# A change to a kernel

A Trainium2 kernel in raw Bass. Each change is traced through the code before it is run; then its result is given, and at the end why.

## The inputs

From the reference program:

~~~python
kernel_name = 'mk_adaln_d4_jaxref_r8_67c218'
~~~

The reference program's inputs, by name, type and shape:

~~~text
L0_attn_u: float32 [1, 2048, 128]
L0_attn_W_in: float32 [128, 2320]
L0_attn_conv_w: float32 [256, 4]
L0_attn_conv_b: float32 [256]
L0_attn_delta_param: float32 [16]
L0_attn_W_gate: float32 [128, 256]
L0_attn_norm_w: float32 [256]
L0_attn_W_out: float32 [256, 128]
L0_ffn_Wg: float32 [8, 128]
L0_ffn_W1: float32 [8, 512, 128]
L0_ffn_b1: float32 [8, 512]
L0_ffn_W2: float32 [8, 128, 512]
L0_ffn_b2: float32 [8, 128]
L0_c: float32 [1, 128]
L0_wmod: float32 [128, 768]
L1_attn_W_write: float32 [128, 128]
L1_attn_W_read: float32 [128, 128]
L1_attn_decay: float32 []
L1_attn_log_alpha: float32 []
L1_ffn_ln_g: float32 [128]
L1_ffn_ln_b: float32 [128]
L1_ffn_bn_g: float32 [128]
L1_ffn_bn_b: float32 [128]
L1_ffn_bn_mean: float32 [128]
L1_ffn_bn_var: float32 [128]
L1_ffn_Wr: float32 [128, 8]
L1_ffn_br: float32 [8]
L1_ffn_W_down: float32 [8, 128, 64]
L1_ffn_b_down: float32 [8, 64]
L1_ffn_W_up: float32 [8, 64, 128]
L1_ffn_b_up: float32 [8, 128]
L1_c: float32 [1, 128]
L1_wmod: float32 [128, 768]
L2_attn_Wq: float32 [8, 128, 128]
L2_attn_bq: float32 [8, 128]
L2_attn_Wk: float32 [8, 128, 128]
L2_attn_bk: float32 [8, 128]
L2_attn_Wv: float32 [8, 128, 128]
L2_attn_bv: float32 [8, 128]
L2_attn_Wo: float32 [8, 128, 128]
L2_attn_bo: float32 [8, 128]
L2_attn_ln1_s: float32 [8, 128]
L2_attn_ln1_b: float32 [8, 128]
L2_attn_Wf1: float32 [8, 128, 512]
L2_attn_bf1: float32 [8, 512]
L2_attn_Wf2: float32 [8, 512, 128]
L2_attn_bf2: float32 [8, 128]
L2_attn_ln2_s: float32 [8, 128]
L2_attn_ln2_b: float32 [8, 128]
L2_ffn_w_gate: float32 [352, 128]
L2_ffn_w_up: float32 [352, 128]
L2_ffn_w_down: float32 [128, 352]
L2_c: float32 [1, 128]
L2_wmod: float32 [128, 768]
L3_attn_W_in: float32 [128, 256]
L3_attn_W_xproj: float32 [128, 128]
L3_attn_W_dt: float32 [64, 128]
L3_attn_b_dt: float32 [128]
L3_attn_W_out: float32 [128, 128]
L3_attn_b_out: float32 [128]
L3_attn_W_res: float32 [128, 32]
L3_attn_A_log: float32 [16]
L3_ffn_gate_w: float32 [16, 128]
L3_ffn_gate_bias: float32 [16]
L3_ffn_Wg: float32 [16, 64, 128]
L3_ffn_Wu: float32 [16, 64, 128]
L3_ffn_Wd: float32 [16, 128, 64]
L3_ffn_Ws_g: float32 [128, 128]
L3_ffn_Ws_u: float32 [128, 128]
L3_ffn_Ws_d: float32 [128, 128]
L3_c: float32 [1, 128]
L3_wmod: float32 [128, 768]
~~~

## The kernel

This version passes the check below. Parts that the changes do not touch are left out, as marked.

~~~python
from contextlib import ExitStack
import numpy as np
import concourse.bass as bass
from concourse import mybir
P = 128
T = 2048
CH = 512
NCH = T // CH
NT = T // P
ALU = mybir.AluOpType
ACT = mybir.ActivationFunctionType
F32 = mybir.dt.float32
AX_X = mybir.AxisListType.X
AX_XY = mybir.AxisListType.XY
class Stage:
# ... lines 16 to 24 left out
    def sb(self, name, *shape):
        return self.ctx.enter_context(self.nc.sbuf_tensor(f"{self.name}_{name}", list(shape), F32))
    def ps(self, name, *shape):
        return self.ctx.enter_context(self.nc.psum_tensor(f"{self.name}_{name}", list(shape), F32))
# ... lines 29 to 45 left out
def over(ap, n, axis=1):
    shape = list(ap.shape)
    return ap.unsqueeze(axis).broadcast_to(shape[:axis] + [n] + shape[axis:])
# ... lines 49 to 77 left out
class Constants:
    def __init__(self, tile):
# ... lines 80 to 85 left out
        self.mean, self.ident, self.upto, self.before, self.bits = (q[n] for n in "mean ident upto before bits".split())
        self.head, self.sel8 = q["head"], q["sel8"]
        self.sel_pair, self.rank, self.eps32, self.h0 = (q[n] for n in "sel_pair rank eps32 h0".split())
# ... lines 89 to 104 left out
def stage_modulation(nc, c, conds, wmods, mod):
    with Stage(nc, "mod") as st:
# ... lines 107 to 112 left out
        ps = st.ps("ps", P, 512)
        loaded, silu, done, step = st.sem("loaded"), st.sem("silu"), st.sem("done"), st.sem("step")
        with nc.Block() as block:
# ... lines 116 to 122 left out
            def _(act):
                act.wait_ge(loaded, 16 * 8)
                nc.scalar.activation(ex[:], cond[:], ACT.Exp, scale=-1.0).then_inc(silu, 1)
            @block.vector
            def _(dve):
# ... lines 128 to 133 left out
                chain.link(nc.vector.tensor_copy(mod[:].rearrange("p l k -> p (l k)"), ps[:, 0:24]))
# ... lines 135 to 144 left out
            def _(pe):
                pe.wait_ge(silu, 2)
                for layer in range(4):
                    for k in range(6):
                        last = nc.tensor.matmul(ps[:, layer * 6 + k:layer * 6 + k + 1], w[:, layer, k * P:(k + 1) * P],
                                                act_c[:, layer:layer + 1], start=True, stop=True)
                last.then_inc(done, 1)
def stage_norm(nc, c, name, x, out, gain, shift, eps):
    with Stage(nc, name) as st:
        sq = st.sb("sq", P, T)
        var, root, r2, ve, rstd = [st.sb(n, P, NT) for n in "var root r2 ve rstd".split()]
        mean = [st.ps(f"mean{j}", P, CH) for j in range(NCH)]
        p_var = st.ps("p_var", P, NT)
        p_r = [st.ps(f"p_r{b}", P, CH) for b in range(3)]
        mean_done, centered, squared, var_done, var_read, log_done, root_done, step, rstd_done, spread, scaled = [
            st.sem(n) for n in ("mean_done centered squared var_done var_read log_done root_done step rstd_done "
                                "spread scaled").split()]
        with nc.Block() as block:
# ... lines 163 to 181 left out
            def _(act):
# ... lines 183 to 187 left out
                nc.scalar.activation(root[:], var[:], ACT.Ln).then_inc(log_done, 1)
                act.wait_ge(log_done, 1)
                nc.scalar.activation(root[:], root[:], ACT.Exp, scale=-0.5).then_inc(root_done, 1)
# ... lines 191 to 211 left out
def stage_conv(nc, c, h, w_x, conv_w, conv_b, xc):
    with Stage(nc, "conv") as st:
        pad = st.sb("pad", P, 2, T + 3)
        acc = st.sb("acc", P, 2, T)
        ps = [st.ps(f"ps{j}", P, CH) for j in range(2 * NCH)]
        zeroed, projected, copied, step, summed = [st.sem(n) for n in "zeroed projected copied step summed".split()]
        with nc.Block() as block:
            @block.tensor
            def _(pe):
                for k in range(2):
                    for j in range(NCH):
                        nc.tensor.matmul(ps[k * NCH + j][:], w_x[:, k * P:(k + 1) * P], h[:, ch(j)],
                                         start=True, stop=True).then_inc(projected, 1)
            @block.scalar
            def _(act):
                for k in range(2):
                    for j in range(NCH):
                        act.wait_ge(projected, k * NCH + j + 1)
                        nc.scalar.activation(pad[:, k, 3 + j * CH:3 + (j + 1) * CH], ps[k * NCH + j][:],
# ... lines 231 to 255 left out
def stage_ssm(nc, c, x, h, xc, w_b, w_c, w_dt, w_gate, w_out, delta, gate):
    with Stage(nc, "ssm") as st:
# ... lines 258 to 266 left out
        z, za, sp_in, sa, se, la, scol, slast, we, es, el = [
            st.sb(n, P, HEADS) for n in "z za sp_in sa se la scol slast we es el".split()]
# ... lines 269 to 283 left out
        hc_ready, x_ready, proj, evac, z_ready, sp_a, sp_e, sp_l, dve_step, gate_exp = [
            st.sem(n) for n in "hc_ready x_ready proj evac z_ready sp_a sp_e sp_l dve_step gate_exp".split()]
        scol_done, srow_done, score_done, diff_done, dec_done, mix_done, scol_read, last_read = [
            st.sem(n) for n in "scol_done srow_done score_done diff_done dec_done mix_done scol_read last_read".split()]
        expd, xw_ready, inter_done, state_done, y_done, act_step, normed, rstd_done = [
            st.sem(n) for n in "expd xw_ready inter_done state_done y_done act_step normed rstd_done".split()]
        gate_copied = st.sem("gate_copied")
        mask_done, carry_done = st.sem("mask_done"), st.sem("carry_done")
        y_scaled, turned, turned_read, out_done = [st.sem(n) for n in "y_scaled turned turned_read out_done".split()]
        with nc.Fori(0, NT) as i:
            tok = bass.ds(i * P, P)
            with ExitStack() as banks, nc.Block() as block:
# ... lines 296 to 321 left out
                def _(act):
                    act.wait_ge(gate_copied, 1)
                    nc.scalar.activation(gt[:], gt[:], ACT.Exp, scale=-1.0).then_inc(gate_exp, 1)
                    act.wait_ge(sp_a, 1)
                    nc.scalar.activation(se[:], sa[:], ACT.Exp, scale=-1.0).then_inc(sp_e, 1)
                    act.wait_ge(sp_e, 1)
                    nc.scalar.activation(se[:], se[:], ACT.Ln, bias=c.col("one")).then_inc(sp_l, 1)
# ... lines 329 to 359 left out
            with ExitStack() as banks, nc.Block() as block:
# ... lines 361 to 414 left out
                def _(act):
                    for q in range(4):
                        act.wait_ge(diff_done, q + 1)
                        nc.scalar.activation(dec[:, 4 * q:4 * q + 4], dec[:, 4 * q:4 * q + 4], ACT.Exp).then_inc(dec_done, 1)
                    act.wait_ge(scol_read, 1)
                    nc.scalar.activation(es[:], scol[:], ACT.Exp).then_inc(expd, 1)
                    act.wait_ge(last_read, 4)
                    nc.scalar.activation(el[:], slast[:], ACT.Exp).then_inc(expd, 1)
                    act.wait_ge(last_read, 5)
                    nc.scalar.activation(we[:], we[:], ACT.Exp).then_inc(expd, 1)
# ... lines 425 to 427 left out
                    nc.scalar.activation(rstd[:], ms[:], ACT.Ln, scale=1.0 / 256, bias=c.col("rms_eps")).then_inc(act_step, 1)
                    act.wait_ge(act_step, 2)
                    nc.scalar.activation(rstd[:], rstd[:], ACT.Exp, scale=-0.5).then_inc(rstd_done, 1)
                @block.vector
                def _(dve):
# ... lines 433 to 443 left out
                    def mix(q):
                        g = dec[:, 4 * q:4 * q + 4]
                        dve.wait_ge(dec_done, q + 1)
                        nc.vector.tensor_tensor(g, g, over(c.upto, 4), ALU.mult).then_inc(mask_done, 1)
# ... lines 448 to 474 left out
                    nc.vector.tensor_tensor(carry[:].rearrange("p (q n) -> p q n", q=8),
                                            p_st[:, 0:256].rearrange("p (q n) -> p q n", q=8), over(c.head, 8),
# ... lines 477 to 527 left out
def stage_route(nc, c, name, h, w_router, n, weights, cwt):
    with Stage(nc, name) as st:
        logits = st.sb("logits", P, NT, n)
        cw = st.sb("cw", P, NT, n)
        done, step, weighed, turned = [st.sem(k) for k in "done step weighed turned".split()]
        p_l = st.ps("p_l", P, NT, n)
        p_t = [st.ps(f"p_t{j}", n, CH) for j in range(NCH)]
# ... lines 535 to 558 left out
def weights_top2(nc, st, c, logits, cw):
    code, hot1, hot2, left = [st.sb(k, P, NT, 8) for k in "code hot1 hot2 left".split()]
    m1, m2, place, e2, den = [st.sb(k, P, NT) for k in "m1 m2 place e2 den".split()]
    gap_ready, exp_ready = st.sem("gap_ready"), st.sem("exp_ready")
    wide8 = lambda t: t[:].unsqueeze(2).broadcast_to([P, NT, 8])
    def act_program(act):
        act.wait_ge(gap_ready, 1)
        nc.scalar.activation(e2[:], e2[:], ACT.Exp).then_inc(exp_ready, 1)
    def dve_program(dve, chain):
# ... lines 568 to 573 left out
        chain.link(nc.vector.tensor_scalar(den[:], e2[:], 1.0, None, ALU.add))
        chain.link(nc.vector.reciprocal(den[:], den[:]))
        chain.link(nc.vector.tensor_tensor(hot2[:], hot2[:], wide8(e2), ALU.mult))
        chain.link(nc.vector.tensor_tensor(hot1[:], hot1[:], hot2[:], ALU.add))
        return nc.vector.tensor_tensor(cw[:], hot1[:], wide8(den), ALU.mult)
    return dve_program, act_program
def stage_experts_gelu(nc, c, x, h, cwt, w1, b1, w2, b2, gate):
    E, K = 8, 4
    units = [(e, k) for e in range(E) for k in range(K)]
    with Stage(nc, "eg") as st:
        act_out = [st.sb(f"act{b}", P, CH) for b in range(2)]
        mixed = [st.sb(f"mixed{b}", P, CH) for b in range(2)]
        p_h = [st.ps(f"p_h{b}", P, CH) for b in range(3)]
        p_w = [st.ps(f"p_w{b}", P, CH) for b in range(2)]
        p_o = st.ps("p_o", P, CH)
        hidden, weight, activated, scaled, summed = [st.sem(n) for n in "hidden weight activated scaled summed".split()]
        with nc.Fori(0, NCH) as j:
            tok = bass.ds(j * CH, CH)
            with nc.Block() as block:
                @block.tensor
                def _(pe):
                    def up(u):
# ... lines 596 to 598 left out
                        nc.tensor.matmul(p_h[u % 3][:], w1[:, e, k * P:(k + 1) * P], h[:, tok],
# ... lines 600 to 634 left out
def weights_grouped(nc, st, c, logits, cw):
    code, scores, biased, hot, left, taken = [st.sb(k, P, NT, 16) for k in "code scores biased hot left taken".split()]
# ... lines 637 to 643 left out
    m, place, total = [st.sb(k, P, NT) for k in "m place total".split()]
# ... lines 645 to 647 left out
    def act_program(act):
        act.wait_ge(asked, 1)
        nc.scalar.activation(scores[:], logits[:], ACT.Exp, scale=-1.0).then_inc(exp_ready, 1)
    def groups(t):
        return t[:].rearrange("p t (g e) -> p (t g) e", g=4)
    def dve_program(dve, chain):
# ... lines 654 to 659 left out
        chain.link(nc.vector.tensor_tensor(biased[:], scores[:], over(bias[:], NT), ALU.add))
# ... lines 661 to 683 left out
def stage_experts_swiglu(nc, c, x, h, cwt, w_g, w_u, w_d, gate):
    U = 9
    with Stage(nc, "es") as st:
        sg = [st.sb(f"sg{b}", P, CH) for b in range(2)]
        mixed = [st.sb(f"mixed{b}", P, CH) for b in range(2)]
        p_g, p_u = [[st.ps(f"p_{n}{b}", P, CH) for b in range(2)] for n in "gu"]
        p_w = [st.ps(f"p_w{b}", P, CH) for b in range(2)]
        p_o = st.ps("p_o", P, CH)
        gates, ups, weight, activated, gated, scaled, summed = [
            st.sem(n) for n in "gates ups weight activated gated scaled summed".split()]
# ... lines 694 to 743 left out
def layer0_experts(nc, c, a, mod, x, h):
    m = mod[:, 0]
    stage_norm(nc, c, "n0b", x, h, m[:, 4:5], m[:, 3:4], 1e-5)
    with Stage(nc, "l0f") as st:
        w1 = st.sb("w1", P, 8, 512)
# ... lines 749 to 753 left out
        load(nc, [(w_router[:], a["L0_ffn_Wg"]), (b1[:], a["L0_ffn_b1"]), (w1[:], a["L0_ffn_W1"]),
                  (w2[:], a["L0_ffn_W2"]), (b2[:], a["L0_ffn_b2"])], "l0f_load")
        stage_route(nc, c, "r0", h, w_router[:], 8, weights_top2, cwt)
        stage_experts_gelu(nc, c, x, h, cwt, w1, b1, w2, b2, m[:, 5:6])
# ... lines 758 to 775 left out
def stage_memory(nc, c, x, hp, w_write, w_read, decay, log_alpha, gate):
    with Stage(nc, "mem") as st:
# ... lines 778 to 785 left out
        rt, wt, wtok, v, vg, rg, sc, reads, tmp = [st.sb(n, P, P) for n in "rt wt wtok v vg rg sc reads tmp".split()]
        p_v, p_wt, p_s, p_r, p_m, p_o = [st.ps(f"p_{n}", P, P) for n in "v wt s r m o".split()]
        gamma_made, step = st.sem("gamma_made"), st.sem("step")
        with nc.Block() as block:
            @block.scalar
            def _(act):
                nc.scalar.activation(alpha[:], log_alpha, ACT.Sigmoid)
                nc.scalar.activation(alpha_inv[:], log_alpha, ACT.Sigmoid, scale=-1.0)
# ... lines 794 to 811 left out
        taken, projected, v_read, turned_read, scored, weighed, r_scaled, read_done, reads_copied, mem_done, out_done, mixed = [
            st.sem(n) for n in ("taken projected v_read turned_read scored weighed r_scaled read_done reads_copied "
                                "mem_done out_done mixed").split()]
        with nc.Fori(0, NT) as i:
            tok = bass.ds(i * P, P)
            with nc.Block() as block:
                @block.tensor
                def _(pe):
# ... lines 820 to 824 left out
                    nc.tensor.matmul(p_r[:], memory[:], rg[:], start=True, stop=False)
# ... lines 826 to 841 left out
                def _(dve):
                    nc.vector.tensor_copy(rt[:], hp[:, bass.ds(i * P + 1, P)]).then_inc(taken, 1)
                    dve.wait_ge(taken, 2)
                    nc.vector.tensor_tensor(rg[:], rt[:], from_start, ALU.mult).then_inc(r_scaled, 1)
# ... lines 846 to 861 left out
def stage_adapter(nc, c, x, z, k, gate):
    with Stage(nc, "ad") as st:
        zs, var, zb = st.sb("zs", P, 1), st.sb("var", P, 1), st.sb("zb", P, 1)
        probs, code, hot = st.sb("probs", P, 8), st.sb("code", P, 8), st.sb("hot", P, 8)
        top, nmax, total, place, amount = [st.sb(n, P, 1) for n in "top nmax total place amount".split()]
# ... lines 867 to 870 left out
        p_l = st.ps("p_l", P, 8)
        p_h = [st.ps(f"p_h{b}", 64, CH) for b in range(2)]
        p_y = [st.ps(f"p_y{b}", P, CH) for b in range(2)]
        step, asked, root, root2, ready, logits, expd, picked, hidden, relued, up, scaled, added = [st.sem(n) for n in (
            "step asked root root2 ready logits expd picked hidden relued up scaled added").split()]
        with nc.Block() as block:
# ... lines 877 to 891 left out
            def _(act):
                nc.scalar.activation(var[:], k["bn_var"][:], ACT.Ln, bias=c.col("ln_eps")).then_inc(root, 1)
                act.wait_ge(root, 1)
                nc.scalar.activation(var[:], var[:], ACT.Exp, scale=-0.5).then_inc(root2, 1)
                act.wait_ge(asked, 1)
                nc.scalar.activation(probs[:], probs[:], ACT.Exp, bias=nmax[:], accum_out=total[:]).then_inc(expd, 1)
# ... lines 898 to 956 left out
def layer1_adapter(nc, c, a, mod, x, h):
    m = mod[:, 1]
    stage_norm(nc, c, "n1b", x, h, m[:, 4:5], m[:, 3:4], 1e-5)
    with Stage(nc, "l1f") as st:
        z = st.sb("z", P, T)
        k = {n: st.sb(n, P, 1) for n in "ln_g ln_b bn_g bn_b bn_mean bn_var".split()}
# ... lines 963 to 972 left out
def stage_linear_attention(nc, c, cur, w):
    with Stage(nc, "la") as st:
# ... lines 975 to 981 left out
        banks = [st.ps(f"bank{b}", P, CH) for b in range(8)]
        p_k, p_q, p_v = [[banks[(3 * j + n) % 8] for j in range(NCH)] for n in range(3)]
        p_o = [banks[(3 * NCH + j) % 8] for j in range(NCH)]
        (step, projected, k_low, k_exp, q_low, q_exp, k_used, q_made, v_used, den_ready, log_done, inverted, refined, v_made,
         attended, activated) = [st.sem(n) for n in ("step projected k_low k_exp q_low q_exp k_used q_made v_used den_ready log_done "
                                           "inverted refined v_made attended activated").split()]
        with nc.Block() as block:
# ... lines 989 to 1000 left out
            def _(act):
                nc.scalar.preload_act_table_set("natural_log_exp_and_others")
                for j in range(NCH):
                    act.wait_ge(k_low, j + 1)
                    nc.scalar.activation(lowk[j % 2][:], lowk[j % 2][:], ACT.Exp).then_inc(k_exp, 1)
                    act.wait_ge(q_low, j + 1)
                    nc.scalar.activation(low[:, ch(j)], low[:, ch(j)], ACT.Exp).then_inc(q_exp, 1)
                for j in range(NCH):
                    act.wait_ge(den_ready, j + 1)
                    nc.scalar.activation(inv[:, ch(j)], low[:, ch(j)], ACT.Ln).then_inc(log_done, 1)
                    act.wait_ge(log_done, j + 1)
                    nc.scalar.activation(inv[:, ch(j)], inv[:, ch(j)], ACT.Exp, scale=-1.0).then_inc(inverted, 1)
# ... lines 1013 to 1016 left out
            def _(dve):
# ... lines 1018 to 1047 left out
                for j in range(NCH):
                    nc.vector.tensor_scalar(low[:, ch(j)], q[:, ch(j)], total[:, 0:1], 1e-6, ALU.mult, ALU.add).then_inc(den_ready, 1)
# ... lines 1050 to 1060 left out
def stage_feed_forward(nc, c, cur, w):
    units = [(j, k) for j in range(NCH) for k in range(FF)]
    with Stage(nc, "ff") as st:
        hid = [st.sb(f"hid{b}", P, CH) for b in range(3)]
        out = [st.sb(f"out{b}", P, CH) for b in range(2)]
        p_h = [st.ps(f"p_h{b}", P, CH) for b in range(3)]
        p_o = [st.ps(f"p_o{b}", P, CH) for b in range(2)]
        hidden, activated, summed, out_done, added = [st.sem(n) for n in "hidden activated summed out_done added".split()]
# ... lines 1069 to 1132 left out
def quantize(nc, chain, src, mag, q, pick, scale, inv, sign, rows, blocks):
# ... lines 1134 to 1137 left out
    chain.link(nc.vector.tensor_reduce(scale, by(mag), AX_X, ALU.max))
    chain.link(nc.vector.tensor_scalar(scale, scale, 1.0 / 6.0, 1e-12, ALU.mult, ALU.max))
    chain.link(nc.vector.reciprocal(inv, scale))
# ... lines 1141 to 1149 left out
    return nc.vector.tensor_tensor(by(q), by(q), wide(scale), ALU.mult)
# ... lines 1151 to 1153 left out
def stage_quantize_weights(nc, c, raw_gu, raw_d, wq_gu, wq_d):
    with Stage(nc, "qw") as st:
        N = 8 * P
        mag, q, pick, sign = [st.sb(n, P, N) for n in "mag q pick sign".split()]
        scale, inv = st.sb("scale", P, 64), st.sb("inv", P, 64)
        p_t = [st.ps(f"p_t{b}", P, CH) for b in range(3)]
        step, signed, quantized, turned = [st.sem(n) for n in "step signed quantized turned".split()]
        with nc.Block() as block:
# ... lines 1162 to 1178 left out
            def _(dve):
                chain = Chain(dve, step)
                dve.wait_ge(signed, 1)
                quantize(nc, chain, raw_gu, mag[0:IP, 0:N], q[0:IP, 0:N], pick[0:IP, 0:N], scale[0:IP, 0:64],
# ... lines 1183 to 1188 left out
                quantize(nc, chain, raw_d, mag[:, 0:INTER], q[:, 0:INTER], pick[:, 0:INTER], scale[:, 0:22],
# ... lines 1190 to 1192 left out
def stage_fp4_mlp(nc, c, x, h, wq_gu, wq_d, gate):
    G = 4
    with Stage(nc, "fp4") as st:
        ht, mag, q, pick, sign = [st.sb(n, P, G * P) for n in "ht mag q pick sign".split()]
        scale, inv = st.sb("scale", P, 32), st.sb("inv", P, 32)
# ... lines 1198 to 1201 left out
        hmag, hq, hpick, hsign = [st.sb(n, P, G * INTER) for n in "hmag hq hpick hsign".split()]
        hscale, hinv = st.sb("hscale", P, G * 22), st.sb("hinv", P, G * 22)
        hqt = st.sb("hqt", IP, G, IK, P)
        step, sliced, turned, copied, signed, quantized, q_turned, q_copied = [st.sem(n) for n in (
            "step sliced turned copied signed quantized q_turned q_copied").split()]
        proj_g, proj_u, silu_done, hid_made, hsigned, hquantized, h_turned, h_copied, out_done = [st.sem(n) for n in (
            "proj_g proj_u silu_done hid_made hsigned hquantized h_turned h_copied out_done").split()]
        with nc.Fori(0, NCH) as j:
            tok = bass.ds(j * CH, CH)
            with ExitStack() as banks, nc.Block() as block:
                p_t = banks.enter_context(nc.psum_tensor("fp4_p_t", [P, G, P], F32))
                p_q = banks.enter_context(nc.psum_tensor("fp4_p_q", [P, G, P], F32))
                p_g, p_u = [[banks.enter_context(nc.psum_tensor(f"fp4_p_{n}{b}", [P, CH], F32)) for b in range(2)]
                            for n in "gu"]
# ... lines 1216 to 1224 left out
                    last.then_inc(q_turned, 1)
                    pe.wait_ge(q_copied, 1)
                    for g in range(G):
                        if g >= 2:
                            pe.wait_ge(silu_done, g - 1)
                            pe.wait_ge(hid_made, g - 1)
                        nc.tensor.matmul(p_g[g % 2][:, 0:INTER], qt[:, g], wq_gu[:, 0:INTER], start=True, stop=True).then_inc(proj_g, 1)
                        nc.tensor.matmul(p_u[g % 2][:, 0:INTER], qt[:, g], wq_gu[:, INTER:2 * INTER], start=True, stop=True).then_inc(proj_u, 1)
                @block.scalar
                def _(act):
                    act.wait_ge(copied, 1)
                    nc.scalar.activation(sign[:], ht[:], ACT.Sign).then_inc(signed, 1)
                    for g in range(G):
                        act.wait_ge(proj_g, g + 1)
                        nc.scalar.activation(sg[:, g], p_g[g % 2][:, 0:INTER], ACT.Silu).then_inc(silu_done, 1)
                    act.wait_ge(hid_made, G)
                    nc.scalar.activation(hsign[:], hid[:].rearrange("p g n -> p (g n)"), ACT.Sign).then_inc(hsigned, 1)
                @block.vector
                def _(dve):
                    chain = Chain(dve, step)
                    nc.vector.tensor_copy(hsl[:].rearrange("p g n -> p (g n)"), h[:, tok]).then_inc(sliced, 1)
                    dve.wait_ge(turned, 1)
                    nc.vector.tensor_copy(ht[:], p_t[:].rearrange("p g n -> p (g n)")).then_inc(copied, 1)
                    dve.wait_ge(copied, 1)
                    dve.wait_ge(signed, 1)
                    quantize(nc, chain, ht[:], mag[:], q[:], pick[:], scale[:], inv[:], sign[:], P, 32).then_inc(quantized, 1)
                    dve.wait_ge(q_turned, 1)
                    nc.vector.tensor_copy(qt[:], p_q[:]).then_inc(q_copied, 1)
                    for g in range(G):
                        dve.wait_ge(silu_done, g + 1)
                        dve.wait_ge(proj_u, g + 1)
                        nc.vector.tensor_tensor(hid[:, g], sg[:, g], p_u[g % 2][:, 0:INTER], ALU.mult).then_inc(hid_made, 1)
                    dve.wait_ge(hid_made, G)
                    dve.wait_ge(hsigned, 1)
                    quantize(nc, chain, hid[:].rearrange("p g n -> p (g n)"), hmag[:], hq[:], hpick[:], hscale[:], hinv[:],
                             hsign[:], P, G * 22).then_inc(hquantized, 1)
                    dve.wait_ge(hquantized, 1)
            with ExitStack() as banks, nc.Block() as block:
                p_h = [banks.enter_context(nc.psum_tensor(f"fp4_p_h{g}", [IP, IK, P], F32)) for g in range(G)]
                p_o = banks.enter_context(nc.psum_tensor("fp4_p_o", [P, CH], F32))
                @block.tensor
                def _(pe):
                    for g in range(G):
                        for k in range(IK):
                            at = g * INTER + k * IP
                            last = nc.tensor.transpose(p_h[g][:, k], hq[:, at:at + IP], c.ident)
                        last.then_inc(h_turned, 1)
                    pe.wait_ge(h_copied, G)
                    for k in range(IK):
                        last = nc.tensor.matmul(p_o[:].rearrange("p (g n) -> p g n", g=G), wq_d[:, k], hqt[:, :, k],
                                                start=(k == 0), stop=(k == IK - 1))
                    last.then_inc(out_done, 1)
                @block.vector
                def _(dve):
                    for g in range(G):
                        dve.wait_ge(h_turned, g + 1)
                        nc.vector.tensor_copy(hqt[:, g], p_h[g][:]).then_inc(h_copied, 1)
                    dve.wait_ge(out_done, 1)
                    nc.vector.scalar_tensor_tensor(out=x[:, tok], in0=p_o[:], scalar=gate, in1=x[:, tok],
                                                   op0=ALU.mult, op1=ALU.add)
            st.zero_semaphores()
def layer2_fp4(nc, c, a, mod, x, h):
    m = mod[:, 2]
    stage_norm(nc, c, "n2b", x, h, m[:, 4:5], m[:, 3:4], 1e-5)
    with Stage(nc, "l2f") as st:
        raw_gu, raw_d = st.sb("raw_gu", IP, 8, P), st.sb("raw_d", P, INTER)
        wq_gu, wq_d = st.sb("wq_gu", P, 2 * INTER), st.sb("wq_d", IP, IK, P)
        load(nc, [(raw_gu[:, 0:4], a["L2_ffn_w_gate"].rearrange("(k p) n -> p k n", p=IP)),
                  (raw_gu[:, 4:8], a["L2_ffn_w_up"].rearrange("(k p) n -> p k n", p=IP)),
                  (raw_d[:], a["L2_ffn_w_down"])], "l2f_load")
        stage_quantize_weights(nc, c, raw_gu[:].rearrange("p k n -> p (k n)"), raw_d[:], wq_gu[:], wq_d[:])
        stage_fp4_mlp(nc, c, x, h, wq_gu, wq_d, m[:, 5:6])
SN = 16
SC = 32
def stage_scan(nc, c, dt_sb, dtx, y_out, tab, a_neg):
    with Stage(nc, "scan") as st:
        rows = [st.sb(f"rows{b}", P, SC, 3, 32) for b in range(2)]
        drive = [st.sb(f"drive{b}", P, SC, 2, 32) for b in range(2)]
        expo = st.sb("expo", P, SC, SN)
        am = [st.sb(f"am{b}", P, SC, SN) for b in range(2)]
# ... lines 1305 to 1317 stand in the diff
         un2_and_ew, gu_ready, g_ready, gsq_ready, g2_ready, lg_ready, smag_ready, rg_ready,
         e2s_ready, den_ready, zeroed) = [st.sem(n) for n in (
             "rows_in dt_a alpha am_made drive_made y_prod y_sum begun h_ready carrier "
             "csq_ready cdot_ready c2_ready lc_ready dal_and_rc rec_ready t2_ready v2_ready lm1_ready "
             "lm2_ready lmag_ready lv_ready rv_ready un_ready terms_ready pl_ready epl_ready w1_ready "
             "un2_and_ew gu_ready g_ready gsq_ready g2_ready lg_ready smag_ready rg_ready "
             "e2s_ready den_ready zeroed").split()]
        def load_rows(sp, t0, b):
            sp.dma_start(rows[b][:], tab[bass.ds(t0, SC), :, :].partition_broadcast(P)).then_inc(rows_in, 16)
        def dt_times_a(t0):
            return nc.gpsimd.tensor_tensor(
                expo[:], dt_sb[:, bass.ds(t0, SC)].unsqueeze(2).broadcast_to([P, SC, SN]),
                over(a_neg[:], SC), ALU.mult)
        def make_drive(pool, t0, b, n):
            nc.gpsimd.tensor_tensor(
                drive[b][:, :, 0], rows[b][:, :, 1, :],
                dtx[:, bass.ds(t0, SC)].unsqueeze(2).broadcast_to([P, SC, 32]), ALU.mult).then_inc(drive_made, 1)
            pool.wait_ge(drive_made, 2 * n - 1)
            nc.gpsimd.tensor_tensor(drive[b][:, :, 1], drive[b][:, :, 0], over(c.eps32, SC),
                                    ALU.add).then_inc(drive_made, 1)
        def make_am(act, b, n):
            to, scale, bias = (am1[b], -0.25, 1.25) if n else (am[b], -1.0, 1.0)
            nc.scalar.activation(to[:], expo[:], ACT.Copy, scale=scale, bias=bias).then_inc(am_made, 1)
        def times_c(b):
            return nc.gpsimd.tensor_tensor(prod[:], rows[b][:, :, 2, :],
                                           hist[b][:].rearrange("p t c n -> p t (c n)"), ALU.mult)
        with nc.Block() as block:
            @block.sync
            def _(sp):
                load_rows(sp, 0, 0)
            @block.gpsimd
            def _(pool):
                dt_times_a(0).then_inc(dt_a, 1)
                nc.gpsimd.memset(rows[1][:], 0.0).then_inc(begun, 1)
                pool.wait_ge(rows_in, 16)
                make_drive(pool, 0, 0, 1)
            @block.scalar
            def _(act):
                nc.scalar.preload_act_table_set("natural_log_exp_and_others")
                act.wait_ge(dt_a, 1)
                nc.scalar.activation(expo[:], expo[:], ACT.Exp).then_inc(alpha, 1)
                act.wait_ge(alpha, 1)
                make_am(act, 0, 0)
                make_am(act, 0, 1)
            @block.vector
            def _(dve):
                nc.vector.memset(rec[:], 1.01)
                nc.vector.memset(hist[1][:], 0.0).then_inc(zeroed, 1)
                dve.wait_ge(zeroed, 1)
                nc.vector.tensor_copy(hist[1][:, SC - 1].rearrange("p c n -> p (c n)"), c.h0).then_inc(begun, 1)
        st.zero_semaphores()
        with nc.Fori(0, T // (2 * SC)) as i:
            t_base = i * (2 * SC)
            with nc.Block() as block:
                @block.sync
                def _(sp):
                    sp.wait_ge(y_prod, 1)
                    load_rows(sp, t_base + SC, 1)
                    sp.wait_ge(y_prod, 2)
                    load_rows(sp, t_base + 2 * SC, 0)
                    sp.wait_ge(rows_in, 32)
                @block.gpsimd
                def _(pool):
                    times_c(1).then_inc(y_prod, 1)
                    dt_times_a(t_base + SC).then_inc(dt_a, 1)
                    pool.wait_ge(rows_in, 16)
                    make_drive(pool, t_base + SC, 1, 1)
                    pool.wait_ge(h_ready, SC)
                    pool.wait_ge(y_sum, 2)
                    times_c(0).then_inc(y_prod, 1)
                    pool.wait_ge(am_made, 2)
                    dt_times_a(t_base + 2 * SC).then_inc(dt_a, 1)
                    pool.wait_ge(rows_in, 32)
                    make_drive(pool, t_base + 2 * SC, 0, 2)
                @block.tensor
                def _(pe):
                    for s in range(2 * SC):
                        b, r = divmod((s - 1) % (2 * SC), SC)
                        nc.tensor.matmul(carr[s % 2][:, 0:32], c.mean, c.eps32, start=True, stop=False)
                        if s:
                            pe.wait_ge(h_ready, s)
                        nc.tensor.matmul(carr[s % 2][:, 0:32], c.mean, hist[b][:, r].rearrange("p c n -> p (c n)"),
                                         start=False, stop=True).then_inc(carrier, 1)
                @block.scalar
                def _(act):
                    for s in range(2 * SC):
                        if s:
                            act.wait_ge(rec_ready, s)
                        nc.scalar.activation(t2[:], rec[:], ACT.Square, bias=c.col("-1")).then_inc(t2_ready, 1)
                        act.wait_ge(t2_ready, s + 1)
                        nc.scalar.activation(lm1[:], t2[:], ACT.Ln, bias=c.col("1e-8")).then_inc(lm1_ready, 1)
                        act.wait_ge(v2_ready, 2 * s + 2)
                        nc.scalar.activation(lv[:], v2[:], ACT.Ln).then_inc(lv_ready, 1)
                        act.wait_ge(lm1_ready, s + 1)
                        nc.scalar.activation(lm2[:], lm1[:], ACT.Exp, scale=0.5).then_inc(lm2_ready, 1)
                        act.wait_ge(lv_ready, s + 1)
                        nc.scalar.activation(rv[:], lv[:], ACT.Exp, scale=-0.5).then_inc(rv_ready, 1)
                        act.wait_ge(carrier, s + 1)
                        nc.scalar.activation(csq[:].rearrange("p c n -> p (c n)"), carr[s % 2][:, 0:32],
                                             ACT.Square).then_inc(csq_ready, 1)
# ... lines 1418 to 1430 stand in the diff
                            nc.scalar.activation(expo[:], expo[:], ACT.Exp).then_inc(alpha, 1)
                        if part in (1, 2):
                            act.wait_ge(alpha, s // SC + 1)
# ... lines 1434 to 1446 stand in the diff
                        b, r = divmod(s, SC)
                        pb, pr = divmod((s - 1) % (2 * SC), SC)
                        h_in = hist[pb][:, pr]
                        if s == SC:
                            dve.wait_ge(rows_in, 16)
                            dve.wait_ge(drive_made, 2)
                            dve.wait_ge(am_made, 2)
                        if s:
                            dve.wait_ge(h_ready, s)
                        nc.vector.tensor_tensor(v[:].rearrange("p c n -> p (c n)"), h_in.rearrange("p c n -> p (c n)"),
                                                c.eps32, ALU.add).then_inc(v2_ready, 1)
                        dve.wait_ge(t2_ready, s + 1)
                        nc.vector.scalar_tensor_tensor(out=v2[:], in0=h_in[:, 0], scalar=2e-10, in1=t2[:],
                                                       op0=ALU.mult, op1=ALU.add).then_inc(v2_ready, 1)
                        flat = lambda t: t[:].rearrange("p c n -> p (c n)")
# ... lines 1462 to 1468 stand in the diff
                        nc.vector.tensor_tensor(aml[:], am[b][:, r], lmag[:], ALU.mult).then_inc(terms_ready, 1)
                        dve.wait_ge(cdot_ready, s + 1)
                        nc.vector.tensor_tensor(dotc[:], cdot[:, 0], cdot[:, 1], ALU.add).then_inc(terms_ready, 1)
                        dve.wait_ge(un_ready, s + 1)
                        nc.vector.tensor_tensor(pl[:], am1[b][:, r], lmag[:], ALU.mult).then_inc(pl_ready, 1)
# ... lines 1474 to 1484 stand in the diff
                        for k in range(2):
                            dve.wait_ge(g_ready, 2 * s + 1 + k)
# ... lines 1487 to 1493 stand in the diff
                            dve.wait_ge(y_prod, b + 1)
                            n = SC // 2
                            nc.vector.tensor_reduce(y_out[:, bass.ds(t_base + SC * b + (part - 4) * n, n)],
                                                    prod[:, (part - 4) * n:(part - 3) * n], AX_X, ALU.add).then_inc(y_sum, 1)
# ... lines 1498 to 1504 stand in the diff
                        nc.vector.scalar_tensor_tensor(out=hist[b][:, r], in0=over(rec[:], 2), scalar=-1.0, in1=ug[:],
                                                       op0=ALU.add, op1=ALU.mult).then_inc(h_ready, 1)
            st.zero_semaphores()
        with nc.Block() as block:
            @block.gpsimd
            def _(pool):
                times_c(1).then_inc(y_prod, 1)
            @block.vector
            def _(dve):
                dve.wait_ge(y_prod, 1)
                nc.vector.tensor_reduce(y_out[:, T:T + SC], prod[:], AX_X, ALU.add).then_inc(y_sum, 1)
def stage_resonant_inputs(nc, c, h, w_in, w_rbc, w_lr, w_dt, b_dt, x_in, sz, dt_sb, dtx, tab):
    with Stage(nc, "ri") as st:
        low = [st.sb(f"low{b}", 64, CH) for b in range(2)]
        sp_in, sp_a = st.sb("sp_in", P, T), st.sb("sp_a", P, T)
        z, z2 = st.sb("z", P, T), st.sb("z2", P, T)
        rbc = st.sb("rbc", P, NT, 96)
        sq = st.sb("sq", P, NT, 32)
        n2 = st.sb("n2", P, NT, 16)
        zero = st.sb("zero", SC, 96)
        (projected, silu_done, low_done, low_copied, dt_done, in_ready, abs_ready, exp_done, rbc_done,
         rbc_read, step, n2_ready, ln_ready, rn_ready, zeroed, rows_ready, stored) = [st.sem(n) for n in (
             "projected silu_done low_done low_copied dt_done in_ready abs_ready exp_done rbc_done "
             "rbc_read step n2_ready ln_ready rn_ready zeroed rows_ready stored").split()]
        with ExitStack() as banks, nc.Block() as block:
            p_p = [banks.enter_context(nc.psum_tensor(f"ri_p{b}", [P, CH], F32)) for b in range(8)]
            @block.tensor
            def _(pe):
                for k in range(2):
                    for j in range(NCH):
                        nc.tensor.matmul(p_p[k * NCH + j][:], w_in[:, k * P:(k + 1) * P], h[:, ch(j)],
                                         start=True, stop=True).then_inc(projected, 1)
            @block.scalar
            def _(act):
                for k, to in enumerate((x_in, sz)):
                    for j in range(NCH):
                        act.wait_ge(projected, k * NCH + j + 1)
                        nc.scalar.activation(to[:, ch(j)], p_p[k * NCH + j][:], ACT.Silu)
        with ExitStack() as banks, nc.Block() as block:
            p_l, p_d, p_r = [[banks.enter_context(nc.psum_tensor(f"ri_p{n}{b}", [P, CH], F32)) for b in range(2)]
                             for n in "ldr"]
            @block.tensor
            def _(pe):
                for j in range(NCH):
                    b = j % 2
                    if j >= 2:
                        pe.wait_ge(low_copied, j - 1)
                    nc.tensor.matmul(p_l[b][0:64, :], w_lr, x_in[:, ch(j)], start=True, stop=True).then_inc(low_done, 1)
                    pe.wait_ge(low_copied, j + 1)
                    if j >= 2:
                        pe.wait_ge(in_ready, j - 1)
                    nc.tensor.matmul(p_d[b][:], w_dt, low[b][:], start=True, stop=True).then_inc(dt_done, 1)
                    if j >= 2:
                        pe.wait_ge(rbc_read, j - 1)
                    for q in range(4):
                        t = 4 * j + q
                        last = nc.tensor.matmul(p_r[b][:, q * 96:(q + 1) * 96], x_in[:, t * P:(t + 1) * P], w_rbc,
                                                start=True, stop=True)
                    last.then_inc(rbc_done, 1)
            @block.scalar
            def _(act):
                nc.scalar.preload_act_table_set("natural_log_exp_and_others")
                for j in range(NCH):
                    act.wait_ge(low_done, j + 1)
                    if j >= 2:
                        act.wait_ge(dt_done, j - 1)
                    nc.scalar.activation(low[j % 2][:], p_l[j % 2][0:64, :], ACT.Copy).then_inc(low_copied, 1)
                for j in range(NCH):
                    act.wait_ge(abs_ready, j + 1)
                    nc.scalar.activation(sp_a[:, ch(j)], sp_a[:, ch(j)], ACT.Exp, scale=-1.0).then_inc(exp_done, 1)
                act.wait_ge(n2_ready, 1)
                nc.scalar.activation(n2[:], n2[:], ACT.Ln).then_inc(ln_ready, 1)
                act.wait_ge(ln_ready, 1)
                nc.scalar.activation(n2[:], n2[:], ACT.Exp, scale=-0.5).then_inc(rn_ready, 1)
            @block.vector
            def _(dve):
                chain = Chain(dve, step)
                nc.vector.memset(zero[:], 0.0).then_inc(zeroed, 1)
                nc.vector.memset(dt_sb[:, T:T + SC], 0.0)
                nc.vector.memset(dtx[:, T:T + SC], 0.0)
# ... lines 1585 to 1595 left out
                chain.link(nc.vector.tensor_tensor(res, res, over(c.eps32, NT), ALU.add))
# ... lines 1597 to 1627 left out
def stage_resonant_output(nc, c, x, y, sz, w_out, b_out, gate):
    with Stage(nc, "ro") as st:
        yz = st.sb("yz", P, T)
        tmp = [st.sb(f"tmp{b}", P, CH) for b in range(2)]
        p_o = [st.ps(f"p_o{j}", P, CH) for j in range(NCH)]
        gated, out_done, biased = [st.sem(n) for n in "gated out_done biased".split()]
# ... lines 1634 to 1648 left out
def layer3_resonance(nc, c, a, mod, x, h):
    m = mod[:, 3]
    stage_norm(nc, c, "n3a", x, h, m[:, 1:2], m[:, 0:1], 1e-5)
    with Stage(nc, "l3a") as st:
# ... lines 1653 to 1656 left out
        a_neg = st.sb("a_neg", P, SN)
# ... lines 1658 to 1666 left out
        with nc.Block() as block:
            @block.scalar
            def _(act):
                nc.scalar.activation(a_neg[:], a_neg[:], ACT.Exp).then_inc(a_exp, 1)
# ... lines 1671 to 1754 left out
~~~

## The check

Each version is built for the chip and then run in the instruction-level simulator with its race detector on. The run must end, and the outputs must be finite and agree with the reference within bounds. A version can fail by a data race, a semaphore race, a deadlock, NaN or inf, wrong values, a read of memory that it has not written, or a refusal by the build. The simulator fills memory that was never written with NaN and refuses most reads of bytes that still belong to an earlier tile.

## Change 1, to the kernel above

~~~diff
--- before.py
+++ after.py
@@ -1305,13 +1305,17 @@
         am1 = [st.sb(f"am1{b}", P, SC, SN) for b in range(2)]
         hist = [st.sb(f"hist{b}", P, SC, 2, SN) for b in range(2)]
         prod = st.sb("prod", P, SC, 32)
-        t2, v2, lm1, lm2, lmag, lv, rv, c2, lc, rc = [
-            st.sb(n, P, SN) for n in "t2 v2 lm1 lm2 lmag lv rv c2 lc rc".split()]
-        dotc, aml, pl, dal, epl, w1, ew, smag, rg, e2s, den, rec = [
-            st.sb(n, P, SN) for n in "dotc aml pl dal epl w1 ew smag rg e2s den rec".split()]
-        v, csq, cdot, un, un2, gu, g2, lg, ug = [st.sb(n, P, 2, SN) for n in "v csq cdot un un2 gu g2 lg ug".split()]
+        t2, v2, lm1, lm2, lmag, lv, rv = [st.sb(n, P, SN) for n in "t2 v2 lm1 lm2 lmag lv rv".split()]
+        dotc, aml, pl, dal, epl, rg, den, rec, g2_dir, lg_dir = [st.sb(n, P, SN) for n in "dotc aml pl dal epl rg den rec g2_dir lg_dir".split()]
+        v, csq, cdot, un, un2, gu, ug = [st.sb(n, P, 2, SN) for n in "v csq cdot un un2 gu ug".split()]
         g, gsq = [[st.sb(f"{n}{k}", P, 2, SN) for k in range(2)] for n in ("g", "gsq")]
         carr = [st.ps(f"carr{b}", P, 512) for b in range(2)]
+        to_act, in_act, to_dve = [st.ps(n, P, 32, SN) for n in "to_act in_act to_dve".split()]
+        c2, w1, g2_floor = (to_act[:, k] for k in range(3))
+        lc, lg_floor, smag = (in_act[:, k] for k in range(3))
+        rc, ew, e2s = (to_dve[:, k] for k in range(3))
+        g2 = [g2_floor, g2_dir[:]]
+        lg = [lg_floor, lg_dir[:]]
         (rows_in, dt_a, alpha, am_made, drive_made, y_prod, y_sum, begun, h_ready, carrier,
          csq_ready, cdot_ready, c2_ready, lc_ready, dal_and_rc, rec_ready, t2_ready, v2_ready, lm1_ready,
          lm2_ready, lmag_ready, lv_ready, rv_ready, un_ready, terms_ready, pl_ready, epl_ready, w1_ready,
@@ -1418,13 +1422,13 @@
                         act.wait_ge(lm2_ready, s + 1)
                         nc.scalar.activation(lmag[:], lm2[:], ACT.Ln, bias=c.col("1e-8")).then_inc(lmag_ready, 1)
                         act.wait_ge(c2_ready, s + 1)
-                        nc.scalar.activation(lc[:], c2[:], ACT.Ln).then_inc(lc_ready, 1)
+                        nc.scalar.activation(lc, c2, ACT.Ln).then_inc(lc_ready, 1)
                         act.wait_ge(lc_ready, s + 1)
-                        nc.scalar.activation(rc[:], lc[:], ACT.Exp, scale=-0.5).then_inc(dal_and_rc, 1)
+                        nc.scalar.activation(rc, lc, ACT.Exp, scale=-0.5).then_inc(dal_and_rc, 1)
                         act.wait_ge(pl_ready, s + 1)
                         nc.scalar.activation(epl[:], pl[:], ACT.Exp).then_inc(epl_ready, 1)
                         act.wait_ge(w1_ready, s + 1)
-                        nc.scalar.activation(ew[:], w1[:], ACT.Exp).then_inc(un2_and_ew, 1)
+                        nc.scalar.activation(ew, w1, ACT.Exp).then_inc(un2_and_ew, 1)
                         part = s % SC - SC // 2
                         if part == 0:
                             act.wait_ge(dt_a, s // SC + 1)
@@ -1434,13 +1438,13 @@
                             make_am(act, 1 - s // SC, part - 1)
                         for k in range(2):
                             act.wait_ge(g2_ready, 2 * s + 1 + k)
-                            nc.scalar.activation(lg[:, k], g2[:, k], ACT.Ln).then_inc(lg_ready, 1)
+                            nc.scalar.activation(lg[k], g2[k], ACT.Ln).then_inc(lg_ready, 1)
                         act.wait_ge(lg_ready, 2 * s + 1)
-                        nc.scalar.activation(smag[:], lg[:, 0], ACT.Exp, scale=0.5).then_inc(smag_ready, 1)
+                        nc.scalar.activation(smag, lg[0], ACT.Exp, scale=0.5).then_inc(smag_ready, 1)
                         act.wait_ge(lg_ready, 2 * s + 2)
-                        nc.scalar.activation(rg[:], lg[:, 1], ACT.Exp, scale=-0.5).then_inc(rg_ready, 1)
+                        nc.scalar.activation(rg[:], lg[1], ACT.Exp, scale=-0.5).then_inc(rg_ready, 1)
                         act.wait_ge(smag_ready, s + 1)
-                        nc.scalar.activation(e2s[:], smag[:], ACT.Exp, scale=-2.0).then_inc(e2s_ready, 1)
+                        nc.scalar.activation(e2s, smag, ACT.Exp, scale=-2.0).then_inc(e2s_ready, 1)
                 @block.vector
                 def _(dve):
                     for s in range(2 * SC):
@@ -1462,7 +1466,7 @@
                         dve.wait_ge(rv_ready, s + 1)
                         nc.vector.tensor_tensor(un[:], v[:], over(rv[:], 2), ALU.mult).then_inc(un_ready, 1)
                         dve.wait_ge(csq_ready, s + 1)
-                        nc.vector.tensor_tensor(c2[:], csq[:, 0], csq[:, 1], ALU.add).then_inc(c2_ready, 1)
+                        nc.vector.tensor_tensor(c2, csq[:, 0], csq[:, 1], ALU.add).then_inc(c2_ready, 1)
                         nc.vector.tensor_tensor(flat(cdot), carr[s % 2][:, 0:32], rows[b][:, r, 0, :],
                                                 ALU.mult).then_inc(cdot_ready, 1)
                         dve.wait_ge(lmag_ready, s + 1)
@@ -1474,11 +1478,11 @@
                         dve.wait_ge(terms_ready, 2 * s + 2)
                         nc.vector.tensor_tensor(dal[:], dotc[:], aml[:], ALU.mult).then_inc(dal_and_rc, 1)
                         dve.wait_ge(dal_and_rc, 2 * s + 2)
-                        nc.vector.tensor_tensor(w1[:], rc[:], dal[:], ALU.mult).then_inc(w1_ready, 1)
+                        nc.vector.tensor_tensor(w1, rc, dal[:], ALU.mult).then_inc(w1_ready, 1)
                         dve.wait_ge(epl_ready, s + 1)
                         nc.vector.tensor_tensor(un2[:], un[:], over(epl[:], 2), ALU.mult).then_inc(un2_and_ew, 1)
                         dve.wait_ge(un2_and_ew, 2 * s + 2)
-                        nc.vector.tensor_tensor(gu[:], un2[:], over(ew[:], 2), ALU.mult).then_inc(gu_ready, 1)
+                        nc.vector.tensor_tensor(gu[:], un2[:], over(ew, 2), ALU.mult).then_inc(gu_ready, 1)
                         dve.wait_ge(gu_ready, s + 1)
                         for k in range(2):
                             nc.vector.tensor_tensor(flat(g[k]), flat(gu), drive[b][:, r, k], ALU.add).then_inc(g_ready, 1)
@@ -1487,7 +1491,7 @@
                             nc.vector.tensor_tensor(flat(gsq[k]), flat(g[k]), flat(g[k]), ALU.mult).then_inc(gsq_ready, 1)
                         for k, floor in enumerate((1e-8, 1e-36)):
                             dve.wait_ge(gsq_ready, 2 * s + 1 + k)
-                            nc.vector.scalar_tensor_tensor(out=g2[:, k], in0=gsq[k][:, 0], scalar=floor, in1=gsq[k][:, 1],
+                            nc.vector.scalar_tensor_tensor(out=g2[k], in0=gsq[k][:, 0], scalar=floor, in1=gsq[k][:, 1],
                                                            op0=ALU.add, op1=ALU.add).then_inc(g2_ready, 1)
                         part = s % SC - SC // 2
                         if part in (4, 5):
@@ -1498,7 +1502,7 @@
                         dve.wait_ge(rg_ready, s + 1)
                         nc.vector.tensor_tensor(ug[:], g[1][:], over(rg[:], 2), ALU.mult).then_inc(den_ready, 1)
                         dve.wait_ge(e2s_ready, s + 1)
-                        nc.vector.tensor_scalar(den[:], e2s[:], 0.5, 0.5, ALU.mult, ALU.add).then_inc(den_ready, 1)
+                        nc.vector.tensor_scalar(den[:], e2s, 0.5, 0.5, ALU.mult, ALU.add).then_inc(den_ready, 1)
                         dve.wait_ge(den_ready, 2 * s + 2)
                         nc.vector.reciprocal(rec[:], den[:]).then_inc(rec_ready, 1)
                         dve.wait_ge(rec_ready, s + 1)
~~~

### Trace

1. Hunks in order.
 - Allocation: SBUF `c2, lc, rc, w1, ew, smag, e2s` and two-plane `g2, lg` go away. SBUF `g2_dir, lg_dir` `[P,16]` arrive. Three PSUM tensors `to_act, in_act, to_dve` of `[P,32,16]` arrive, with planes 0..2 as views.
 - ACT: `lc`, `rc`, `ew` use views.
 - ACT: `lg[k]`, `smag`, `rg`, `e2s` use views and lists.
 - DVE: writes `c2`.
 - DVE: `w1` reads `rc`; `gu` reads `over(ew, 2)`.
 - DVE: writes `g2[k]`.
 - DVE: `den` reads `e2s`.
 - No semaphore, wait or increment changes.

2. Space. Each new PSUM tensor is 32*16*4 = 2048 bytes, one bank. `carr` is two tensors of 512*4 = 2048 bytes. The stage holds 5 banks of 8. Does an outer stage hold banks? Lines 1658 to 1666 and the call sites are left out, but `stage_resonant_inputs`, which makes the `dt_sb, dtx, tab` that the scan consumes, opens `p_p` with 8 full banks, so nothing outside it holds PSUM at that point. All five tensors here are whole banks, so planes of different tensors never share a bank. SBUF shrinks: 7*64 + 2*128 = 704 bytes leave and 2*64 = 128 come in.

3. Python forms. `c2, w1, g2_floor = (to_act[:, k] for k in range(3))` yields three APs of shape `[P,16]`. `over(ew, 2)` uses `.shape` and `.unsqueeze` on an AP, giving `[P,2,16]` with step 0, the shape it gave before. Does any printed line still write `c2[:]`, `g2[:, k]` or `lg[:, 1]`? Every use is in the hunks, and each is rewritten. `flat` is applied only to `cdot`, `gu`, `g[k]` and `gsq[k]`, which are still sliceable tensors. The list `g2 = [g2_floor, g2_dir[:]]` matches the `enumerate((1e-8, 1e-36))` order: index 0 takes 1e-8 and feeds `smag`, index 1 takes 1e-36 and feeds `rg`. The values are as before.

4. Operand legality. The Trainium skill's PSUM page says a VectorE instruction given two tensor inputs from PSUM reads the second as zeros.
 - `w1`: `rc` in PSUM, `dal` in SBUF: one.
 - `gu`: `un2` in SBUF, `ew` in PSUM: one.
 - `den`: only `e2s`.
 - `c2` and `g2[k]`: inputs `csq` and `gsq`, both SBUF.
 - `cdot`: `carr` in PSUM, `rows` in SBUF, unchanged.
 PSUM writes are all F32, 4-byte, at offsets 0, 64 and 128. GpSimd's `times_c`, `dt_times_a` and `make_drive` touch only SBUF, and no DMA names the three tensors. All are legal.

5. The same page makes two engines on one bank and quadrant collide even at disjoint columns, so each bank now needs order across its planes. Start with `to_act`: DVE writes planes 0, 1, 2; ACT reads them. Take s = 0.
 - DVE writes `c2`, c2_ready = 1. ACT waits 1 and reads it, lc_ready = 1.
 - Can DVE write `w1` while ACT still reads `c2`? ACT waits `lc_ready` 1 before `rc`, whose completion brings `dal_and_rc`; DVE needs `dal_and_rc` 2, meaning its own `dal` plus `rc`. One increment alone cannot satisfy it. Ordered.
 - Can DVE write `g2_floor` while ACT reads `w1`? The reader is `ew`, incrementing `un2_and_ew`; DVE waits 2*0+2 = 2, which takes both `un2` and `ew`, before `gu`, and `g2` follows. Ordered.
 - `g2[1]` goes to `g2_dir` in SBUF. Can DVE therefore issue it while ACT reads `g2_floor`? Yes, and harmlessly, since it is off the bank. Its inputs are `gsq[1]`, SBUF.

6. `to_act` across steps: can `c2` at s = 1 be written while ACT reads `g2_floor` of s = 0? That read increments `lg_ready` to 1. ACT waits `lg_ready` 2*s+1 = 1 before `smag`, then smag_ready, then `e2s`. DVE waits `e2s_ready` 1 before `den`, well before the `c2` of s = 1. Closed by `dve.wait_ge(e2s_ready, s + 1)`. At s = 31 the numbers are 63, 32, 32 and the chain is identical.

7. `to_dve`: ACT writes `rc, ew, e2s`; DVE reads them.
 - `ew` write against the DVE read of `rc`: that reader is `w1`, and ACT has `act.wait_ge(w1_ready, s + 1)` first. Closed.
 - `e2s` write against the DVE read of `ew`: `gu` increments `gu_ready`, DVE waits it before `g`, then g_ready, gsq_ready, g2_ready; ACT's `lg` waits `g2_ready` 2s+1 and 2s+2, before `e2s`. Closed.
 - `rc` write at s+1 against the `den` read of `e2s` at s: `den_ready` is waited at 2s+2, covering `ug` and `den`, before `reciprocal` raises `rec_ready` to s+1. ACT at step s+1 begins with `act.wait_ge(rec_ready, s)` in its own index, the same value. Closed.
 - Writes before reads: `dal_and_rc` 2s+2, `un2_and_ew` 2s+2 and `e2s_ready` s+1 each cover the producer.

8. `in_act`: only ACT touches it. `lc` written then read under `lc_ready` s+1. `lg_floor` written under lg_ready 2s+1, then read by `smag`; `smag` read under smag_ready s+1. The `smag` instruction reads plane 1 and writes plane 2 of one bank; the collision rule concerns two engines, and this is one. Overwrites at the next step come after `rec_ready`, which depends on `e2s`, the last reader. No other engine means no collision.

9. The y reduction in parts 4 and 5 sits between the `g2` writes and `ug`; it touches `prod` and `y_out`, SBUF. `make_am` and the mid-step `expo` Exp are SBUF to SBUF. PE writes only `carr[s % 2]`, separate banks, with waits unchanged.

10. Loop edges. At s = 63 DVE's last `den` read completes before `rec` and `hist`. Each engine program ends with the Block, followed by `st.zero_semaphores()`, and the next trip restarts at 0 with values as in step 5. The next trip's `c2` is written before any read, so no stale or never-written plane is read; planes 3..31 are never touched. The first trip needs no seed in these banks: `rec` and `hist[1]` are still the only values carried in. Matmul accumulate flags play no role, as no matmul targets the three banks.

11. Weighing. No wait was lost, so a deadlock or semaphore race has no source. Values are unchanged fp32. The riskiest new access is DVE's write of `w1` into the bank from which ACT read `c2`; it is closed by `dve.wait_ge(dal_and_rc, 2 * s + 2)`. Next is the write of `g2_floor` beside `w1`, closed by `un2_and_ew` 2s+2. The forecast is that the version passes.

Verdict before the run: it passes the check (chance of passing: 94 in 100).

### Result

The version passed the check. It also gave the right result on a Trainium2 chip.

## Why change 1 passed

A near version failed with a data race:

~~~text
PsumBankConflict: PSUM bank conflict (core 0): Activation READ(scan_by_dve2) and the earlier DVE WRITE(scan_by_dve2) both use PSUM bank 3, partitions 0-31, and nothing orders them: the earlier instruction is DVE instruction #2415 and engine Activation is only synchronized with DVE instructions through #2414.
[cut]
~~~

From that version to this one:

~~~diff
--- before.py
+++ after.py
@@ -1307,13 +1307,14 @@
         prod = st.sb("prod", P, SC, 32)
         t2, v2, lm1, lm2, lmag, lv, rv = [st.sb(n, P, SN) for n in "t2 v2 lm1 lm2 lmag lv rv".split()]
-        dotc, aml, pl, dal, epl, rg, den, rec = [st.sb(n, P, SN) for n in "dotc aml pl dal epl rg den rec".split()]
+        dotc, aml, pl, dal, epl, rg, den, rec, g2_dir, lg_dir = [st.sb(n, P, SN) for n in "dotc aml pl dal epl rg den rec g2_dir lg_dir".split()]
         v, csq, cdot, un, un2, gu, ug = [st.sb(n, P, 2, SN) for n in "v csq cdot un un2 gu ug".split()]
         g, gsq = [[st.sb(f"{n}{k}", P, 2, SN) for k in range(2)] for n in ("g", "gsq")]
         carr = [st.ps(f"carr{b}", P, 512) for b in range(2)]
-        by_dve, by_dve2, by_act, by_act2 = [st.ps(n, P, 8, SN) for n in "by_dve by_dve2 by_act by_act2".split()]
-        c2, w1 = by_dve[:, 0], by_dve[:, 1]
-        g2 = by_dve2[:, 0:2]
-        lc, rc, ew = by_act[:, 0], by_act[:, 1], by_act[:, 2]
-        lg, smag, e2s = by_act2[:, 0:2], by_act2[:, 2], by_act2[:, 3]
+        to_act, in_act, to_dve = [st.ps(n, P, 32, SN) for n in "to_act in_act to_dve".split()]
+        c2, w1, g2_floor = (to_act[:, k] for k in range(3))
+        lc, lg_floor, smag = (in_act[:, k] for k in range(3))
+        rc, ew, e2s = (to_dve[:, k] for k in range(3))
+        g2 = [g2_floor, g2_dir[:]]
+        lg = [lg_floor, lg_dir[:]]
         (rows_in, dt_a, alpha, am_made, drive_made, y_prod, y_sum, begun, h_ready, carrier,
          csq_ready, cdot_ready, c2_ready, lc_ready, dal_and_rc, rec_ready, t2_ready, v2_ready, lm1_ready,
@@ -1438,9 +1439,9 @@
                         for k in range(2):
                             act.wait_ge(g2_ready, 2 * s + 1 + k)
-                            nc.scalar.activation(lg[:, k], g2[:, k], ACT.Ln).then_inc(lg_ready, 1)
+                            nc.scalar.activation(lg[k], g2[k], ACT.Ln).then_inc(lg_ready, 1)
                         act.wait_ge(lg_ready, 2 * s + 1)
-                        nc.scalar.activation(smag, lg[:, 0], ACT.Exp, scale=0.5).then_inc(smag_ready, 1)
+                        nc.scalar.activation(smag, lg[0], ACT.Exp, scale=0.5).then_inc(smag_ready, 1)
                         act.wait_ge(lg_ready, 2 * s + 2)
-                        nc.scalar.activation(rg[:], lg[:, 1], ACT.Exp, scale=-0.5).then_inc(rg_ready, 1)
+                        nc.scalar.activation(rg[:], lg[1], ACT.Exp, scale=-0.5).then_inc(rg_ready, 1)
                         act.wait_ge(smag_ready, s + 1)
                         nc.scalar.activation(e2s, smag, ACT.Exp, scale=-2.0).then_inc(e2s_ready, 1)
@@ -1491,5 +1492,5 @@
                         for k, floor in enumerate((1e-8, 1e-36)):
                             dve.wait_ge(gsq_ready, 2 * s + 1 + k)
-                            nc.vector.scalar_tensor_tensor(out=g2[:, k], in0=gsq[k][:, 0], scalar=floor, in1=gsq[k][:, 1],
+                            nc.vector.scalar_tensor_tensor(out=g2[k], in0=gsq[k][:, 0], scalar=floor, in1=gsq[k][:, 1],
                                                            op0=ALU.add, op1=ALU.add).then_inc(g2_ready, 1)
                         part = s % SC - SC // 2
~~~

The Trainium skill's PSUM page sets the deciding rule: two engines must not touch one bank and quadrant together, even at disjoint columns. The floor loop is the weakest place. DVE writes `g2[0]`, then `g2[1]` after waiting only on `gsq_ready`, while ACT starts `lg[0]` once `g2_ready` reaches 2s+1. Nothing makes the second DVE write wait for that ACT read.

Here `g2 = [g2_floor, g2_dir[:]]` puts the second plane in SBUF, so the overlap is off the bank. The near version had `g2 = by_dve2[:, 0:2]`, both planes in one bank. Its message names an Activation READ and a DVE WRITE of `scan_by_dve2`, bank 3, with DVE instruction #2415 unordered and #2414 the last one synchronized. Likely #2414 is the write of plane 0, #2415 that of plane 1, and the reader the `Ln` on plane 0.

The other sharing of `to_act` and `to_dve` alternates under waits. `w1` follows `dal_and_rc` 2s+2, which needs `rc`, itself behind ACT's read of `c2`. `g2_floor` follows `un2_and_ew` 2s+2. The next `c2` follows `e2s_ready` s+1. `ew` follows `w1_ready`, and `e2s` follows `g2_ready`, behind the read of `ew`. `in_act` is touched by ACT alone.

The trace in hindsight. The forecast was right. Step 5 decided it: it asked whether `g2[1]` may be issued while ACT reads `g2_floor` and closed that on `g2_dir` being in SBUF, exactly the near version's fault. Steps 6 and 7 closed the rest.

Step 10 is false where it says "`rec` and `hist[1]` are still the only values carried in": the opening block also prepares `rows`, `drive[0]`, `am[0]` and `am1[0]`. None lies in the new banks, so the verdict stands.

Step 2 inferred the outer PSUM use from another stage, with the call sites left out; the accepted build settles that 5 banks fit. Step 11 ranked the `w1` write as riskiest, although the `g2` pair was closer to failing.

To carry over. When operands move into shared PSUM banks, pair every access by one engine, read or write, with the other engine's accesses to any plane in that bank. Look first at a loop that releases its first plane to the reader before it writes the second.
